# A change to a kernel

A Trainium2 kernel in raw Bass. Each change is traced through the code before it is run; then its result is given, and at the end why.

## The inputs

From the reference program:

~~~python
kernel_name = 'mk_conv_preact_d2_conv_nchw64_r2_238195'
~~~

The reference program's inputs, by name, type and shape:

~~~text
x: float32 [4, 32, 128, 128]
L0_conv_W_in: float32 [255, 32]
L0_conv_W_dw: float32 [85, 1, 3, 3]
L0_conv_fft_weight: float32 [85, 1, 1, 8, 5]
L0_conv_W_out: float32 [32, 85]
L1_conv_W_in: float32 [255, 32]
L1_conv_W_dw: float32 [85, 1, 3, 3]
L1_conv_fft_weight: float32 [85, 1, 1, 8, 5]
L1_conv_W_out: float32 [32, 85]
~~~

## The kernel

This version passes the check below. Parts that the changes do not touch are left out, as marked.

~~~python
from contextlib import ExitStack
import numpy as np
import concourse.bass as bass
import concourse.mybir as mybir
F32 = mybir.dt.float32
F16 = mybir.dt.float16
I32 = mybir.dt.int32
ALU = mybir.AluOpType
ACT = mybir.ActivationFunctionType
AX = mybir.AxisListType
LAYERS = 2
B, C, H, W = 4, 32, 128, 128
HID = 85
P = 8
Q = 4
BW = W // Q
TH, TW = 16, 8
PIX = TH * TW
STRIPS = BW // TW
TPS = H // TH
TPI = STRIPS * TPS
LT = B * TPI
TILES = LAYERS * LT
ALL = LAYERS * B * STRIPS
SC = (H + 2) * TW
SW = H * TW
IW = H * BW
GC = Q * HID
XS = 16.0
WS = 32.0
BS = 256.0
US = 1 / 128
SS = XS * WS
EPS = 1e-5
HI, LO = 0, 1
LEAD = 3
DRAIN = 4
WARM = 32
OUT = 4
KH = P * (P // 2 + 1)
A, BB, T = range(3)
KINDS = 3
GROUPS = [((HI, 0, HI), (HI, 1, HI)),
# ... lines 44 to 46 left out
PASSES = [(A, -1), (A, 0), (A, 1), (BB, -1), (BB, 0), (BB, 1), (T, -1)]
NPASS = len(PASSES)
ORDER = (0, 1, -1)
PROJECTIONS = 3
TAPS = 11
PLACED = PROJECTIONS + TAPS
PAIRS_HI = [(k, q) for k in (0, 1, 3) for q in range(Q)]
PAIRS_LO = [(2, q) for q in range(Q)]
THIRDS = [(k, q) for q in range(Q) for k in range(3)]
PIECES = ((0, 72), (72, H))
FIRST_LOADS = [(PAIRS_HI[0::2], PAIRS_LO[0::2], THIRDS[0::3]), (PAIRS_HI[1::2], PAIRS_LO[1::2], THIRDS[1::3]),
               ([], [], THIRDS[2::3])]
STATS = [(0, 0), (0, 1), (1, 0), (0, 2), (1, 1), (0, 3), (1, 2), (1, 3)]
GATHER = {1: 8, 2: 36, 3: 40, 4: 68, 5: 72, 6: 100, 7: 132}
READ, AGGREGATE = 1, 5
SUMMING = {1: range(8), 2: (17, 21, 24, 25, 29, 32, 33, 37), 3: (49, 53, 56, 57, 61, 64, 65, 69)}
def build(nc, x_in, edges_in, w_raw, w_fft, w_out, basis, inverse, squares, fold, sums, y_out):
    ctx = ExitStack()
    with ctx:
        def sb(name, shape, dt=F32):
            return ctx.enter_context(nc.sbuf_tensor(name, shape, dt))
        def sem(name):
            return ctx.enter_context(nc.semaphore(name))
# ... lines 70 to 73 left out
        parts = [sb(f"parts{i}", [128, 2, 3, SC], F16) for i in range(2)]
        stack = [sb(f"stack{i}", [128, KINDS, Q, SC], F16) for i in range(2)]
        yo = [sb(f"yo{i}", [128, SW]) for i in range(2)]
        edge = [yo[0][:, :].rearrange("p (b s h) -> p b s h", b=B, s=2), edge1]
        bas = sb("bas", [128, 2, 128], F16)
        inv = sb("inv", [128, 2, 128], F16)
        squares_sb = sb("squares_sb", [128, 2, 128])
        id32, same = squares_sb[:, 0, :], squares_sb[:, 1, :]
        own = sb("own", [128, Q])
        apart = sb("apart", [128, Q, 2 * STRIPS * 6])
        fold_sb = sb("fold_sb", [KH, 128])
        raw = [sb(f"raw{i}", [128, 12 * HID]) for i in range(LAYERS)]
        win = [r[:, 0:3 * HID] for r in raw]
        wdw = [r[:, 3 * HID:] for r in raw]
        fft = [sb(f"fft{i}", [KH, HID]) for i in range(LAYERS)]
        vh = sb("vh", [128, 9, HID], F16)
        vl = sb("vl", [128, 9, HID], F16)
        wh = sb("wh", [128, 3 * HID], F16)
# ... lines 92 to 99 left out
        cw = [sb(f"cw{i}", [128, NPASS, HID], F16) for i in range(LAYERS)]
        pw = [sb(f"pw{i}", [128, 2, HID], F16) for i in range(LAYERS)]
# ... lines 102 to 104 left out
        osc = [sb(f"osc{i}", [128, 1]) for i in range(LAYERS)]
        st = [sb(f"st{i}", [128, 2 * STRIPS, 6]) for i in range(LAYERS)]
        gathered = sb("gathered", [128, Q, 2 * STRIPS * 6])
        inside = sb("inside", [128, 2])
        mv = sb("mv", [128, len(STATS), 2])
        ve = sb("ve", [128, 1])
        power = sb("power", [128, 1])
        nr = sb("nr", [128, 3])
        rstd = sb("rstd", [128, len(STATS)])
        rstd_edge = sb("rstd_edge", [128, len(STATS), 2])
        table = sb("table", [128, 1])
        uh = sb("uh", [128, 2, GC], F16)
        ul = sb("ul", [128, 2, GC], F16)
        g = sb("g", [128, 2, GC])
        y32 = sb("y32", [128, 2, GC])
        yh = sb("yh", [128, 2, GC], F16)
        yl = sb("yl", [128, 2, GC], F16)
        f = sb("f", [128, 2, GC])
        ft = sb("ft", [HID, 2 * OUT, Q, 128])
        def bank(name):
            return ctx.enter_context(nc.psum_tensor(name, [128, 512], F32))
        ps_s = [bank("ps_s0"), bank("ps_s1")]
        ps_u = [bank("ps_u0"), bank("ps_u1")]
        ps_g, ps_z, ps_ft, ps_o = (bank(n) for n in ("ps_g", "ps_z", "ps_ft", "ps_o"))
        turned = [ps_g[0:3, 0:128], ps_o[0:3, 0:128]]
        folded = [ps_u[0][:, 0:HID], ps_o[:, 128:128 + HID]]
        everywhere = [ps_z[:, 0:3], ps_o[:, 256:259]]
        s_id = sem("s_id")
        s_basis = sem("s_basis")
# ... lines 134 to 147 left out
        s_weff = sem("s_weff")
        s_chain = sem("s_chain")
        s_projection = sem("s_projection")
        s_taps = sem("s_taps")
# ... lines 152 to 172 left out
        s_xn = sem("s_xn")
        s_xh = sem("s_xh")
        s_xl = sem("s_xl")
        s_stk = [[sem(f"s_stk_{kind}{i}") for kind in ("pairs", "thirds")] for i in range(2)]
        s_first = [[[sem(f"s_first_{by}_{kind}_{i}") for kind in ("pairs", "thirds")] for by in ("sp", "pool", "act")]
                   for i in range(len(PIECES))]
        s_u = sem("s_u")
        s_uh = sem("s_uh")
        s_ul = sem("s_ul")
        s_z = sem("s_z")
        s_y = sem("s_y")
        s_yh = sem("s_yh")
        s_yl = sem("s_yl")
        s_gate = sem("s_gate")
# ... lines 187 to 195 left out
        def need(eng, semaphore, value):
            if value > 0:
                eng.wait_ge(semaphore, value)
        def steps():
            return range(-LEAD, TILES + DRAIN)
        def live(i, offset):
            return 0 <= i + offset < TILES
        def layer(tile):
            return tile // LT
        def place(strip):
            return strip // (B * STRIPS), strip // STRIPS % B, strip % STRIPS
        def staged(i, parts_of_a_strip):
            if i < 0:
                at = 2 * (i + LEAD)
                return 1, [p for p in parts_of_a_strip.values() if at <= p < at + 2 or i == -1 and p > at]
            strip, at = i // TPS + 2, i % TPS
            return strip, [parts_of_a_strip[at]] if at in parts_of_a_strip and strip < ALL else []
        def norms(strip):
            return strip + 3 + 2 * (strip // STRIPS) + (1 if strip % STRIPS < STRIPS - 1 else 2)
        def splits(strip, n):
            return len(ORDER) * (strip + 1) + n + 1
        def load_pair(eng, strip, load, loaded, a=0, z=SC):
            k, q = load
            (part, dx, _), (part2, dx2, _) = GROUPS[k]
            src = parts[strip % 2][C * q:C * q + C, part, dx + 1:dx2 + 2, a:z]
            if dx2 == dx:
                src = src.broadcast_to([C, 2, z - a])
            eng.dma_start(stack[strip % 2][C * k:C * k + C, A:BB + 1, q, a:z], src).then_inc(loaded, 16)
        def load_third(eng, strip, load, loaded, a=0, z=SC):
            k, q = load
            z = min(z, SC - TW * k)
            eng.dma_start(stack[strip % 2][C * k:C * k + C, T, q, a:z],
                          parts[strip % 2][C * q:C * q + C, LO, 0, a + TW * k:z + TW * k]).then_inc(loaded, 16)
        def load_strip(eng, strip):
# ... lines 230 to 237 left out
            for load in PAIRS_LO:
                load_pair(eng, strip, load, s_stk[strip % 2][0])
            eng.wait_ge(s_xl, splits(strip, ORDER.index(-1)))
            for load in THIRDS:
                load_third(eng, strip, load, s_stk[strip % 2][1])
        def load_piece(eng, piece, by):
            (hi, lo, thirds), loaded = FIRST_LOADS[by], s_first[piece][by]
            first, last = PIECES[piece]
            a, z = (TW * (1 + first) if first else 0), (TW * (1 + last) if last < H else SC)
            before = len(ORDER) * piece
            for k in (0, 1, 3):
                _, (_, dx, _) = GROUPS[k]
                eng.wait_ge(s_xh, before + ORDER.index(dx) + 1)
                for load in hi:
                    if load[0] == k:
                        load_pair(eng, 0, load, loaded[0], a, z)
            eng.wait_ge(s_xl, before + ORDER.index(1) + 1)
            for load in lo:
                load_pair(eng, 0, load, loaded[0], a, z)
            eng.wait_ge(s_xl, before + ORDER.index(-1) + 1)
            for load in thirds:
                load_third(eng, 0, load, loaded[1], a - 2 * TW if a else 0, z - 2 * TW if z < SC else SC)
        def store(sp, strip):
            at = (strip - B * STRIPS) * SW
            sp.wait_ge(s_res, (strip + 1) * TPS // OUT)
            sp.dma_start(y_out[:, at:at + SW], yo[strip % 2][:, :]).then_inc(s_out[strip % 2], 16)
        @block.sync
        def _(sp):
# ... lines 266 to 278 left out
            sp.dma_start(raw[1][:, :], w_raw[1]).then_inc(s_w[1], 16)
            sp.dma_start(fft[1][:, :], w_fft[1]).then_inc(s_w[1], 16)
            load_image(1)
            for piece in range(len(PIECES)):
                load_piece(sp, piece, 0)
            for strip in range(1, ALL):
                load_strip(sp, strip)
                if strip == 1:
                    sp.dma_start(edge[0][:, 1:B, :, :], edges_in[:, 1:B, :, :]).then_inc(s_edge_in[1], 16)
                    load_image(2)
                if strip == 4:
# ... lines 290 to 297 left out
        def _(pe):
# ... lines 299 to 306 left out
            def spread_out(l, everywhere):
                pe.wait_ge(s_spread, l + 1)
                mm(everywhere, ones[:, :], spread[:, l, :], start=True, stop=True).then_inc(s_top, 1)
# ... lines 310 to 313 left out
            spread_out(0, everywhere[0])
            pe.wait_ge(s_basis, 32)
            pe.wait_ge(s_wo, 16 * LAYERS)
            pe.wait_ge(s_xl, len(ORDER))
            for k in range(WARM):
                mm(ps_ft[:, 0:256], bas[:, 0, :], inv[:, :, :].rearrange("p a n -> p (a n)"), start=True, stop=True)
            def pixels(kind, i, q, dy, rows=128):
                at = TW * (1 + TH * (i % TPS) + dy)
                return stack[(i // TPS) % 2][0:rows, kind, q, at:at + PIX]
            def conv(i, q):
                w = cw[layer(i)]
                for m, (kind, dy) in enumerate(PASSES):
                    rows = 3 * C if kind == T else 128
                    mm(ps_s[i % 2][:, HID * q:HID * (q + 1)], pixels(kind, i, q, dy, rows), w[0:rows, m, :],
                       start=(q == 0 and m == 0), stop=False)
            def project(bank, which, i, bands):
                for q in bands:
                    t = mm(bank[:, HID * q:HID * (q + 1)], pixels(A, i, q, 0), pw[layer(i)][:, which, :],
                           start=(q == 0), stop=(q == Q - 1))
                return t
            def stacks_loaded(tile, kind):
                def count(loads):
                    return 16 * (len(loads[0] + loads[1]), len(loads[2]))[kind]
                strip = tile // TPS
                if strip == 0:
                    for by, loads in enumerate(FIRST_LOADS):
                        need(pe, s_first[tile // (TPS // 2)][by][kind], count(loads))
                else:
                    pe.wait_ge(s_stk[strip % 2][kind], (strip + 1) // 2 * count((PAIRS_HI, PAIRS_LO, THIRDS)))
            def begins(tile):
                return tile % TPS == 0 or tile == TPS // 2
            def conv_begins(i):
                if begins(i):
                    stacks_loaded(i, 1)
                if i % LT == 0:
                    pe.wait_ge(s_projection, PROJECTIONS * (layer(i) + 1))
                    pe.wait_ge(s_taps, TAPS * (layer(i) + 1))
            for i in steps():
                if i == -1:
                    weights(1, turned[1], folded[1])
                if i == 1:
                    spread_out(1, everywhere[1])
                if i > 0 and live(i, 0):
                    need(pe, s_f, i - 1)
# ... lines 358 to 377 left out
                    o.then_inc(s_o, 1)
                if live(i, 0):
                    need(pe, s_gelu, i)
                    project(ps_g, 1, i, range(Q // 2))
                    if i > 0:
                        conv(i, 1)
                if live(i, 3):
                    if begins(i + 3):
                        stacks_loaded(i + 3, 0)
                    if (i + 3) % LT == 0:
                        pe.wait_ge(s_projection, PROJECTIONS * (layer(i + 3) + 1))
                        pe.wait_ge(s_weff, layer(i + 3) + 1)
                    need(pe, s_uh, i + 2)
                    need(pe, s_ul, i + 2)
                    project(ps_u[(i + 3) % 2], 0, i + 3, range(Q)).then_inc(s_u, 1)
                if live(i, 0):
                    project(ps_g, 1, i, range(Q // 2, Q)).then_inc(s_gate, 1)
                    conv(i, 2)
                if i == -1:
                    conv_begins(0)
                    conv(0, 0)
                    conv(0, 1)
                if live(i, 2):
                    k = i % 2
                    need(pe, s_uh, i + 3)
                    need(pe, s_y, i + 2)
                    mm(ps_z[:, 0:GC], bas[:, 0, :], uh[:, k, :], start=True, stop=False)
                    mm(ps_z[:, 0:GC], bas[:, 1, :], uh[:, k, :], start=False, stop=False)
                    need(pe, s_ul, i + 3)
                    mm(ps_z[:, 0:GC], bas[:, 0, :], ul[:, k, :], start=False, stop=True).then_inc(s_z, 1)
                if live(i, 0):
                    conv(i, 3)
                    s, k = ps_s[i % 2], i % 2
# ... lines 411 to 416 left out
        def _(act):
# ... lines 418 to 420 left out
            def hi_of_projection(l):
                act.wait_ge(s_scaled, l + 1)
                need(act, s_projection, PROJECTIONS * l)
                need(act, s_wl, l)
                nc.scalar.activation(wh[:, :], win[l], ACT.Copy).then_inc(s_wh, 1)
            def hi_of_taps(l):
                act.wait_ge(s_merged, l + 1)
                need(act, s_taps, TAPS * l)
                need(act, s_vl, l)
                nc.scalar.activation(vh[:, :, :].rearrange("p t o -> p (t o)"), wdw[l], ACT.Copy).then_inc(s_vh, 1)
# ... lines 431 to 447 left out
            def placing(l, n):
                if n < PROJECTIONS:
                    projection(l, n)
                elif n < PROJECTIONS + 8:
                    taps(l, (n - PROJECTIONS) // 4, (n - PROJECTIONS) % 4)
                else:
                    third(l, n - PROJECTIONS - 8)
            def hi(strip, dx, rows):
                nc.scalar.activation(
                    parts[strip % 2][:, HI, 1 + dx, TW:TW + SW].rearrange("p (r w) -> p r w", w=TW)[:, rows],
                    xn[:, rows, 1 + dx:1 + dx + TW], ACT.Copy).then_inc(s_xh, 1)
            def hi_part(strip, dx):
                act.wait_ge(s_xn, norms(strip))
                if dx == ORDER[0]:
                    need(act, s_s, (strip - 2) * TPS + 1)
                hi(strip, dx, slice(0, H))
            def hi_piece(piece):
                act.wait_ge(s_xn, 2 * piece + 2)
                for dx in ORDER:
                    hi(0, dx, slice(*PIECES[piece]))
            act.wait_ge(s_table, 1)
            nc.scalar.activation(table[:, :], table[:, :], ACT.Gelu)
            act.wait_ge(s_zero, 4 + LAYERS)
            hi_piece(0)
            hi_of_projection(0)
            hi_of_taps(0)
            hi_piece(1)
            load_piece(act, 0, 2)
            for n in (*range(PROJECTIONS), *range(PLACED - 3, PLACED)):
                placing(0, n)
            load_piece(act, 1, 2)
            for i in steps():
                if i < 0:
                    for part in staged(i, {1: 1, 3: 3, 5: 5})[1]:
                        hi_part(1, ORDER[part // 2])
                if live(i, -2):
                    need(act, s_ftp, i - 1)
                    need(act, s_o, (i - 2 - 2 * OUT) // OUT + 1)
                    nc.scalar.activation(ft[:, (i - 2) % (2 * OUT), :, :].rearrange("p q n -> p (q n)"), ps_ft[0:HID, 0:Q * 128],
                                         ACT.Copy).then_inc(s_ft, 1)
                if live(i, 3):
                    k = (i + 3) % 2
                    need(act, s_u, i + 4)
                    need(act, s_z, i + 2)
                    nc.scalar.activation(uh[:, k, :], ps_u[k][:, 0:GC], ACT.Copy, scale=US).then_inc(s_uh, 1)
                if live(i, 0):
                    need(act, s_gate, i + 1)
                    need(act, s_f, i - 1)
                    nc.scalar.activation(g[:, i % 2, :], ps_g[:, 0:GC], ACT.Gelu,
                                         scale=gsc[layer(i)][:, 0:1]).then_inc(s_gelu, 1)
                if live(i, 2):
                    need(act, s_y, i + 3)
                    need(act, s_s, i + 1)
                    nc.scalar.activation(yh[:, i % 2, :], y32[:, i % 2, :], ACT.Copy).then_inc(s_yh, 1)
                strip, mine = staged(i, {1: 1, 3: 3, 5: 5})
                if i >= 0:
                    for part in mine:
                        hi_part(strip, ORDER[part // 2])
                if i == 54:
                    hi_of_projection(1)
                if i == 58:
                    hi_of_taps(1)
                if 71 <= i <= 120 and i % TPS in (0, TPS - 1):
                    placing(1, 2 * ((i + 1) // TPS - 9) + (i % TPS == 0))
        @block.gpsimd
        def _(pool):
            nc.gpsimd.memset(power[:, :], -0.5).then_inc(s_power, 1)
            pool.wait_ge(s_power, 1)
            nc.gpsimd.memset(edge[1][:, :, :, :], 0.0).then_inc(s_cleared, 1)
            def send(e):
# ... lines 518 to 543 left out
            for piece in range(len(PIECES)):
                load_piece(pool, piece, 1)
            for i in steps():
                if live(i, 2):
                    k = i % 2
                    need(pool, s_s, i + 1)
                    need(pool, s_yh, i + 3)
                    nc.gpsimd.tensor_tensor(yl[:, k, :], y32[:, k, :], yh[:, k, :], ALU.subtract).then_inc(s_yl, 1)
                for e, at in GATHER.items():
                    if i == at:
# ... lines 554 to 566 left out
        def _(dve):
            links = [0]
            v = nc.vector
            def link(ins):
                links[0] += 1
                ins.then_inc(s_chain, 1)
                dve.wait_ge(s_chain, links[0])
# ... lines 574 to 584 left out
            def scales(l):
                dve.wait_ge(s_top, l + 1)
                every = everywhere[l]
                v.tensor_scalar(tops[:, l, 0:1], every[:, 0:1], 1e-30, None, ALU.max)
                link(v.tensor_reduce(tops[:, l, 1:2], every[:, 1:3], AX.X, ALU.max))
                link(v.tensor_scalar(tops[:, l, 1:2], tops[:, l, 1:2], 1e-30, None, ALU.max))
                link(v.tensor_scalar(p2[:, l, :].bitcast(I32), tops[:, l, :].bitcast(I32), 0x7F800000, None,
                                     ALU.bitwise_and))
                link(v.reciprocal(ip2[:, l, :], p2[:, l, :]))
                v.tensor_scalar(gsc[l][:, :], p2[:, l, 0:1], 1.0 / SS, None, ALU.mult)
                v.tensor_scalar(osc[l][:, :], p2[:, l, 0:1], p2[:, l, 1:2], 1.0 / SS, ALU.mult, ALU.mult)
            def scale(l):
                v.tensor_scalar(win[l], win[l], ip2[:, l, 0:1], WS, ALU.mult, ALU.mult).then_inc(s_scaled, 1)
# ... lines 598 to 603 left out
            def lo_of_projection(l):
                dve.wait_ge(s_wh, l + 1)
                need(dve, s_projection, PROJECTIONS * l)
                v.tensor_tensor(wl[:, :], win[l], wh[:, :], ALU.subtract).then_inc(s_wl, 1)
# ... lines 608 to 612 left out
            def spectrum(l):
                dve.wait_ge(s_fold, l + 1)
                v.tensor_scalar(weff[l][:, :], folded[l], ip2[:, l, 1:2], 1.0 / (BS * BS * US),
                                ALU.mult, ALU.mult).then_inc(s_weff, 1)
            def first_taps():
                dve.wait_ge(s_vl, 1)
                for kind in (A, BB):
                    for k in range(4):
                        _, dx, part = GROUPS[k][kind]
                        v.tensor_copy(cw[0][C * k:C * k + C, 3 * kind:3 * kind + 3, :],
                                      (vh, vl)[part][C * k:C * k + C, dx + 1::3, :]).then_inc(s_taps, 1)
            def image_stats(b, n):
                rows = H // (2 * STRIPS)
                if b == 0:
                    dve.wait_ge(s_x0[n // 2], 16)
                elif n == 0:
                    dve.wait_ge(s_x[b], 16)
                    if b == 1:
                        dve.wait_ge(s_apart, 1)
                    else:
                        dve.wait_ge(s_sent, 16 * STATS.index((0, b - 1)))
                last = v.bn_stats(st[0][:, n, :], x[:, b, rows * n:rows * n + rows, :].rearrange("p r w -> p (r w)"))
                if n == 2 * STRIPS - 1:
                    if b == 0:
                        link(last)
                    else:
                        last.then_inc(s_st, 1)
# ... lines 640 to 673 left out
            NORMALIZING = [(aggregate, variance), (refine, refine_more), (inverse_root, edge_root)]
# ... lines 675 to 689 left out
            def norm(strip):
                l, b, _ = place(strip)
                dve.wait_ge(s_norm, STATS.index((l, b)) + 1)
                dve.wait_ge(s_xl, splits(strip - 1, len(ORDER) - 1))
                normalize(strip, slice(0, H))
            def norm_piece(piece):
                dve.wait_ge(s_norm, 1)
                normalize(0, slice(*PIECES[piece]))
            def lo(strip, dx, rows):
                part = parts[strip % 2][:, :, 1 + dx, TW:TW + SW].rearrange("p a (r w) -> p a r w", w=TW)
                v.tensor_tensor(part[:, LO, rows], xn[:, rows, 1 + dx:1 + dx + TW], part[:, HI, rows],
                                ALU.subtract).then_inc(s_xl, 1)
            def lo_part(strip, dx):
                dve.wait_ge(s_xn, norms(strip))
                dve.wait_ge(s_xh, splits(strip, ORDER.index(dx)))
                lo(strip, dx, slice(0, H))
            def lo_piece(piece):
                dve.wait_ge(s_xn, 2 * piece + 2)
                for dx in ORDER:
                    dve.wait_ge(s_xh, len(ORDER) * piece + ORDER.index(dx) + 1)
                    lo(0, dx, slice(*PIECES[piece]))
            v.memset(table[:, :], 0.0).then_inc(s_table, 1)
            v.memset(ones[:, :], 1.0)
            link(v.memset(amax[:, :, :], 0.0))
            for i in range(2):
                v.memset(parts[i][:, :, :, 0:TW], 0.0).then_inc(s_zero, 1)
                v.memset(parts[i][:, :, :, SC - TW:SC], 0.0).then_inc(s_zero, 1)
            for l in range(LAYERS):
# ... lines 718 to 722 left out
            for q in range(Q):
                last = v.memset(own[C * q:C * q + C, q:q + 1], 1.0)
            link(last)
            for n in range(2 * STRIPS):
                image_stats(0, n)
            part_bands()
            maxima(0)
# ... lines 730 to 735 left out
            edge_root(0)
            norm_piece(0)
            scales(0)
            scale(0)
            merge(0)
            lo_piece(0)
            norm_piece(1)
            lo_of_projection(0)
            lo_of_taps(0)
            lo_piece(1)
            first_taps()
            spectrum(0)
            for i in steps():
                if live(i, -1):
                    k = (i - 1) % 2
# ... lines 751 to 769 left out
                def split_beside():
                    strip, mine = staged(i, {0: 0, 2: 2, 4: 4, 6: 6})
                    for part in mine:
                        if part == 0:
                            norm(strip)
                        else:
                            lo_part(strip, ORDER[part // 2 - 1])
                if i >= -1 or i == -LEAD:
                    split_beside()
                if live(i, 3):
                    k = (i + 3) % 2
                    need(dve, s_uh, i + 4)
                    need(dve, s_z, i + 2)
                    v.scalar_tensor_tensor(ul[:, k, :], ps_u[k][:, 0:GC], US, uh[:, k, :],
                                           ALU.mult, ALU.subtract).then_inc(s_ul, 1)
                if live(i, 2):
                    k = i % 2
                    need(dve, s_z, i + 3)
                    need(dve, s_yl, i + 1)
                    v.tensor_tensor(y32[:, k, :].rearrange("p (q o) -> p q o", q=Q),
                                    ps_z[:, 0:GC].rearrange("p (q o) -> p q o", q=Q),
                                    weff[layer(i + 2)][:, None, :].broadcast_to([128, Q, HID]),
                                    ALU.mult).then_inc(s_y, 1)
                if i == -2:
                    split_beside()
                if i == -LEAD:
                    maxima(1)
                if i == -1:
                    turned_maxima(1)
                if i == 2:
                    scales(1)
                    spectrum(1)
                for b, beside in SUMMING.items():
# ... lines 803 to 805 left out
                    if 0 <= i - at - AGGREGATE < len(NORMALIZING):
                        for piece in NORMALIZING[i - at - AGGREGATE]:
                            piece(e)
                for piece, at in ((scale, 53), (merge, 57), (lo_of_projection, 61), (lo_of_taps, 65)):
                    if i == at:
                        piece(1)
def fourier():
# ... lines 813 to 831 left out
def constants():
# ... lines 833 to 839 left out
        hi = m.astype(np.float16)
# ... lines 841 to 845 left out
    return {"basis": np.stack(split(full), 1), "inverse": np.stack(split(full.T), 1), "squares": np.stack([np.eye(128), np.tile(np.eye(C), (Q, Q))], 1).astype(np.float32),
            "fold": fold}
def kernel(**inputs):
# ... lines 849 to 855 left out
    for l in range(LAYERS):
        raw = {k: np.asarray(inputs[f"L{l}_conv_{k}"]) for k in ("W_in", "W_dw", "fft_weight", "W_out")}
        w_in = np.tile(raw["W_in"].T, (Q, 1))
# ... lines 859 to 864 left out
    ap = {k: nc.dram_tensor("in_" + k, a.shape, mybir.dt.from_np(a.dtype), kind="ExternalInput").ap()
          for k, a in arrays.items()}
    y = nc.dram_tensor("out_y", (Q * C, B * IW), F32, kind="ExternalOutput").ap()
    sums = [nc.dram_tensor(f"sums{e}", (128, 2 * STRIPS * 6), F32, kind="Internal").ap() for e in range(len(STATS))]
# ... lines 869 to 874 left out
~~~

## The check

Each version is built for the chip and then run in the instruction-level simulator with its race detector on. The run must end, and the outputs must be finite and agree with the reference within bounds. A version can fail by a data race, a semaphore race, a deadlock, NaN or inf, wrong values, a read of memory that it has not written, or a refusal by the build. The simulator fills memory that was never written with NaN and refuses most reads of bytes that still belong to an earlier tile.

## Change 1, to the kernel above

~~~diff
--- before.py
+++ after.py
@@ -33,10 +33,13 @@
 SS = XS * WS
 EPS = 1e-5
 HI, LO = 0, 1
-LEAD = 3
+LEAD = 2
 DRAIN = 4
-WARM = 32
+WARM = (6, 4, 8, 4, 6)
 OUT = 4
+PAIR, GROUP = 2, 4
+PAIRS, GROUPS_OF_TILES = TILES // PAIR, TILES // GROUP
+SPECTRA = (0, 0, 1)
 KH = P * (P // 2 + 1)
 A, BB, T = range(3)
 KINDS = 3
@@ -54,12 +57,13 @@
 PAIRS_LO = [(2, q) for q in range(Q)]
 THIRDS = [(k, q) for q in range(Q) for k in range(3)]
 PIECES = ((0, 72), (72, H))
-FIRST_LOADS = [(PAIRS_HI[0::2], PAIRS_LO[0::2], THIRDS[0::3]), (PAIRS_HI[1::2], PAIRS_LO[1::2], THIRDS[1::3]),
-               ([], [], THIRDS[2::3])]
+FIRST_LOADS = [[(PAIRS_HI[0::2], PAIRS_LO[0::2], THIRDS[0::3]), (PAIRS_HI[1::2], PAIRS_LO[1::2], THIRDS[1::3]),
+                ([], [], THIRDS[2::3])],
+               [(PAIRS_HI[i::2], PAIRS_LO[i::2], THIRDS[i::2]) for i in range(2)]]
 STATS = [(0, 0), (0, 1), (1, 0), (0, 2), (1, 1), (0, 3), (1, 2), (1, 3)]
 GATHER = {1: 8, 2: 36, 3: 40, 4: 68, 5: 72, 6: 100, 7: 132}
 READ, AGGREGATE = 1, 5
-SUMMING = {1: range(8), 2: (17, 21, 24, 25, 29, 32, 33, 37), 3: (49, 53, 56, 57, 61, 64, 65, 69)}
+SUMMING = {1: range(8), 2: (17, 21, 25, 26, 29, 33, 34, 37), 3: (49, 53, 57, 61, 65, 66, 69, 70)}
 def build(nc, x_in, edges_in, w_raw, w_fft, w_out, basis, inverse, squares, fold, sums, y_out):
     ctx = ExitStack()
     with ctx:
@@ -77,15 +81,16 @@
         edge = [yo[0][:, :].rearrange("p (b s h) -> p b s h", b=B, s=2), edge1]
         bas = sb("bas", [128, 2, 128], F16)
         inv = sb("inv", [128, 2, 128], F16)
+        id16 = sb("id16", [128, 128], F16)
         squares_sb = sb("squares_sb", [128, 2, 128])
         id32, same = squares_sb[:, 0, :], squares_sb[:, 1, :]
         own = sb("own", [128, Q])
-        apart = sb("apart", [128, Q, 2 * STRIPS * 6])
-        fold_sb = sb("fold_sb", [KH, 128])
-        raw = [sb(f"raw{i}", [128, 12 * HID]) for i in range(LAYERS)]
+        turned_results = sb("turned_results", [128, 2 * OUT * Q * 128])
+        raw = [turned_results[:, 0:12 * HID], yo[1][:, 0:12 * HID]]
+        last = turned_results[0:KH, (2 * OUT - 1) * Q * 128:]
+        fold_sb, fft = last[:, 0:128], [last[:, 128 + HID * i:128 + HID * (i + 1)] for i in range(LAYERS)]
         win = [r[:, 0:3 * HID] for r in raw]
         wdw = [r[:, 3 * HID:] for r in raw]
-        fft = [sb(f"fft{i}", [KH, HID]) for i in range(LAYERS)]
         vh = sb("vh", [128, 9, HID], F16)
         vl = sb("vl", [128, 9, HID], F16)
         wh = sb("wh", [128, 3 * HID], F16)
@@ -105,6 +110,7 @@
         osc = [sb(f"osc{i}", [128, 1]) for i in range(LAYERS)]
         st = [sb(f"st{i}", [128, 2 * STRIPS, 6]) for i in range(LAYERS)]
         gathered = sb("gathered", [128, Q, 2 * STRIPS * 6])
+        apart = gathered
         inside = sb("inside", [128, 2])
         mv = sb("mv", [128, len(STATS), 2])
         ve = sb("ve", [128, 1])
@@ -113,21 +119,21 @@
         rstd = sb("rstd", [128, len(STATS)])
         rstd_edge = sb("rstd_edge", [128, len(STATS), 2])
         table = sb("table", [128, 1])
-        uh = sb("uh", [128, 2, GC], F16)
-        ul = sb("ul", [128, 2, GC], F16)
+        xt = sb("xt", [128, PAIR, 2, 128], F16)
+        xf = sb("xf", [128, 2, 2, GROUP * 128], F16)
+        xs = sb("xs", [3 * C, 2, Q, GROUP * 128], F16)
         g = sb("g", [128, 2, GC])
         y32 = sb("y32", [128, 2, GC])
         yh = sb("yh", [128, 2, GC], F16)
         yl = sb("yl", [128, 2, GC], F16)
         f = sb("f", [128, 2, GC])
-        ft = sb("ft", [HID, 2 * OUT, Q, 128])
+        ft = turned_results[0:HID, :].rearrange("p (t q n) -> p t q n", q=Q, n=128)
         def bank(name):
             return ctx.enter_context(nc.psum_tensor(name, [128, 512], F32))
         ps_s = [bank("ps_s0"), bank("ps_s1")]
-        ps_u = [bank("ps_u0"), bank("ps_u1")]
-        ps_g, ps_z, ps_ft, ps_o = (bank(n) for n in ("ps_g", "ps_z", "ps_ft", "ps_o"))
+        ps_xt, ps_x, ps_g, ps_z, ps_ft, ps_o = (bank(n) for n in ("ps_xt", "ps_x", "ps_g", "ps_z", "ps_ft", "ps_o"))
         turned = [ps_g[0:3, 0:128], ps_o[0:3, 0:128]]
-        folded = [ps_u[0][:, 0:HID], ps_o[:, 128:128 + HID]]
+        folded = [ps_z[:, 8:8 + HID], ps_o[:, 128:128 + HID]]
         everywhere = [ps_z[:, 0:3], ps_o[:, 256:259]]
         s_id = sem("s_id")
         s_basis = sem("s_basis")
@@ -176,9 +182,14 @@
         s_stk = [[sem(f"s_stk_{kind}{i}") for kind in ("pairs", "thirds")] for i in range(2)]
         s_first = [[[sem(f"s_first_{by}_{kind}_{i}") for kind in ("pairs", "thirds")] for by in ("sp", "pool", "act")]
                    for i in range(len(PIECES))]
-        s_u = sem("s_u")
-        s_uh = sem("s_uh")
-        s_ul = sem("s_ul")
+        s_id16 = sem("s_id16")
+        s_xt_made = sem("s_xt_made")
+        s_xt = sem("s_xt")
+        s_dft = sem("s_dft")
+        s_xfh = sem("s_xfh")
+        s_xfl = sem("s_xfl")
+        s_xs_first = [[sem(f"s_xs_first_{by}_{h}") for by in ("sp", "pool", "act")] for h in range(2)]
+        s_xs = [sem(f"s_xs{i}") for i in range(2)]
         s_z = sem("s_z")
         s_y = sem("s_y")
         s_yh = sem("s_yh")
@@ -205,9 +216,6 @@
         def place(strip):
             return strip // (B * STRIPS), strip // STRIPS % B, strip % STRIPS
         def staged(i, parts_of_a_strip):
-            if i < 0:
-                at = 2 * (i + LEAD)
-                return 1, [p for p in parts_of_a_strip.values() if at <= p < at + 2 or i == -1 and p > at]
             strip, at = i // TPS + 2, i % TPS
             return strip, [parts_of_a_strip[at]] if at in parts_of_a_strip and strip < ALL else []
         def norms(strip):
@@ -241,7 +249,7 @@
             for load in THIRDS:
                 load_third(eng, strip, load, s_stk[strip % 2][1])
         def load_piece(eng, piece, by):
-            (hi, lo, thirds), loaded = FIRST_LOADS[by], s_first[piece][by]
+            (hi, lo, thirds), loaded = FIRST_LOADS[piece][by], s_first[piece][by]
             first, last = PIECES[piece]
             a, z = (TW * (1 + first) if first else 0), (TW * (1 + last) if last < H else SC)
             before = len(ORDER) * piece
@@ -251,12 +259,30 @@
                 for load in hi:
                     if load[0] == k:
                         load_pair(eng, 0, load, loaded[0], a, z)
+            if piece == 0:
+                for q in range(Q):
+                    load_spectrum(eng, 0, q, s_xs_first[0][by], (by,))
             eng.wait_ge(s_xl, before + ORDER.index(1) + 1)
             for load in lo:
                 load_pair(eng, 0, load, loaded[0], a, z)
             eng.wait_ge(s_xl, before + ORDER.index(-1) + 1)
             for load in thirds:
                 load_third(eng, 0, load, loaded[1], a - 2 * TW if a else 0, z - 2 * TW if z < SC else SC)
+        def turns_at(p):
+            return PAIR * p - 12 if p >= 8 else p - 4
+        def leaves_at(h):
+            return turns_at(2 * h + 1) + 2
+        def loads_at(h, q):
+            return 4 * h - 6 + q if h > 2 else (3, 3, 4, 4)[q]
+        turning = {turns_at(p): p for p in range(4, PAIRS)}
+        transforming = {turns_at(p) + 1: p for p in range(4, PAIRS)}
+        leaving = {leaves_at(h): h for h in range(2, GROUPS_OF_TILES)}
+        def load_spectrum(eng, h, q, loaded, rows=range(3)):
+            need(eng, s_z, GROUP * (h - 1))
+            for k in rows:
+                eng.wait_ge((s_xfh, s_xfl)[SPECTRA[k]], h + 1)
+                eng.dma_start(xs[C * k:C * k + C, h % 2, q, :],
+                              xf[C * q:C * q + C, h % 2, SPECTRA[k], :]).then_inc(loaded, 16)
         def store(sp, strip):
             at = (strip - B * STRIPS) * SW
             sp.wait_ge(s_res, (strip + 1) * TPS // OUT)
@@ -281,6 +307,8 @@
             load_image(1)
             for piece in range(len(PIECES)):
                 load_piece(sp, piece, 0)
+            for q in (0, 1):
+                load_spectrum(sp, 1, q, s_xs_first[1][0])
             for strip in range(1, ALL):
                 load_strip(sp, strip)
                 if strip == 1:
@@ -314,9 +342,37 @@
             spread_out(0, everywhere[0])
             pe.wait_ge(s_basis, 32)
             pe.wait_ge(s_wo, 16 * LAYERS)
-            pe.wait_ge(s_xl, len(ORDER))
-            for k in range(WARM):
-                mm(ps_ft[:, 0:256], bas[:, 0, :], inv[:, :, :].rearrange("p a n -> p (a n)"), start=True, stop=True)
+            pe.wait_ge(s_id16, 1)
+            def warm(n):
+                for _ in range(n):
+                    mm(ps_ft[:, 0:256], bas[:, 0, :], inv[:, :, :].rearrange("p a n -> p (a n)"), start=True, stop=True)
+            def turn(p):
+                strip = PAIR * p // TPS
+                pe.wait_ge(s_xl, (1 if p < 2 else 1 + len(ORDER)) if strip == 0 else splits(strip, 0))
+                need(pe, s_xt, p)
+                for j in range(PAIR):
+                    at = TW + PIX * ((PAIR * p + j) % TPS)
+                    for part in (HI, LO):
+                        col = 128 * (2 * j + part)
+                        m = mm(ps_xt[:, col:col + 128], parts[strip % 2][:, part, 1, at:at + PIX], id16[:, :],
+                               start=True, stop=True)
+                m.then_inc(s_xt_made, 1)
+            def transform(p):
+                pe.wait_ge(s_xt, p + 1)
+                if p % 2 == 0:
+                    need(pe, s_xfh, p // 2)
+                    need(pe, s_xfl, p // 2)
+                for j in range(PAIR):
+                    out = ps_x[:, 128 * ((PAIR * p + j) % GROUP):128 * ((PAIR * p + j) % GROUP) + 128]
+                    mm(out, xt[:, j, HI, :], bas[:, 0, :], start=True, stop=False)
+                    mm(out, xt[:, j, HI, :], bas[:, 1, :], start=False, stop=False)
+                    m = mm(out, xt[:, j, LO, :], bas[:, 0, :], start=False, stop=True)
+                m.then_inc(s_dft, 1)
+            for p in range(4):
+                turn(p)
+                warm(WARM[p])
+                transform(p)
+            warm(WARM[4])
             def pixels(kind, i, q, dy, rows=128):
                 at = TW * (1 + TH * (i % TPS) + dy)
                 return stack[(i // TPS) % 2][0:rows, kind, q, at:at + PIX]
@@ -326,17 +382,26 @@
                     rows = 3 * C if kind == T else 128
                     mm(ps_s[i % 2][:, HID * q:HID * (q + 1)], pixels(kind, i, q, dy, rows), w[0:rows, m, :],
                        start=(q == 0 and m == 0), stop=False)
-            def project(bank, which, i, bands):
+            def gate(i, bands):
                 for q in bands:
-                    t = mm(bank[:, HID * q:HID * (q + 1)], pixels(A, i, q, 0), pw[layer(i)][:, which, :],
+                    t = mm(ps_g[:, HID * q:HID * (q + 1)], pixels(A, i, q, 0), pw[layer(i)][:, 1, :],
                            start=(q == 0), stop=(q == Q - 1))
                 return t
+            def spectra_loaded(h):
+                if h == 0:
+                    for by in range(3):
+                        pe.wait_ge(s_xs_first[0][by], 16 * Q)
+                elif h == 1:
+                    for by in range(2):
+                        pe.wait_ge(s_xs_first[1][by], 16 * 2 * 3)
+                else:
+                    pe.wait_ge(s_xs[h % 2], 16 * 3 * Q * (h // 2))
             def stacks_loaded(tile, kind):
                 def count(loads):
                     return 16 * (len(loads[0] + loads[1]), len(loads[2]))[kind]
                 strip = tile // TPS
                 if strip == 0:
-                    for by, loads in enumerate(FIRST_LOADS):
+                    for by, loads in enumerate(FIRST_LOADS[tile // (TPS // 2)]):
                         need(pe, s_first[tile // (TPS // 2)][by][kind], count(loads))
                 else:
                     pe.wait_ge(s_stk[strip % 2][kind], (strip + 1) // 2 * count((PAIRS_HI, PAIRS_LO, THIRDS)))
@@ -344,14 +409,15 @@
                 return tile % TPS == 0 or tile == TPS // 2
             def conv_begins(i):
                 if begins(i):
+                    stacks_loaded(i, 0)
                     stacks_loaded(i, 1)
                 if i % LT == 0:
                     pe.wait_ge(s_projection, PROJECTIONS * (layer(i) + 1))
                     pe.wait_ge(s_taps, TAPS * (layer(i) + 1))
             for i in steps():
-                if i == -1:
+                if i == 3:
                     weights(1, turned[1], folded[1])
-                if i == 1:
+                if i == 4:
                     spread_out(1, everywhere[1])
                 if i > 0 and live(i, 0):
                     need(pe, s_f, i - 1)
@@ -378,33 +444,32 @@
                     o.then_inc(s_o, 1)
                 if live(i, 0):
                     need(pe, s_gelu, i)
-                    project(ps_g, 1, i, range(Q // 2))
+                    gate(i, range(Q // 2))
                     if i > 0:
                         conv(i, 1)
-                if live(i, 3):
-                    if begins(i + 3):
-                        stacks_loaded(i + 3, 0)
-                    if (i + 3) % LT == 0:
-                        pe.wait_ge(s_projection, PROJECTIONS * (layer(i + 3) + 1))
-                        pe.wait_ge(s_weff, layer(i + 3) + 1)
-                    need(pe, s_uh, i + 2)
-                    need(pe, s_ul, i + 2)
-                    project(ps_u[(i + 3) % 2], 0, i + 3, range(Q)).then_inc(s_u, 1)
+                if i in turning:
+                    turn(turning[i])
                 if live(i, 0):
-                    project(ps_g, 1, i, range(Q // 2, Q)).then_inc(s_gate, 1)
+                    gate(i, range(Q // 2, Q)).then_inc(s_gate, 1)
                     conv(i, 2)
                 if i == -1:
                     conv_begins(0)
                     conv(0, 0)
                     conv(0, 1)
                 if live(i, 2):
-                    k = i % 2
-                    need(pe, s_uh, i + 3)
+                    if (i + 2) % LT == 0:
+                        pe.wait_ge(s_projection, PROJECTIONS * (layer(i + 2) + 1))
+                        pe.wait_ge(s_weff, layer(i + 2) + 1)
+                    if (i + 2) % GROUP == 0:
+                        spectra_loaded((i + 2) // GROUP)
                     need(pe, s_y, i + 2)
-                    mm(ps_z[:, 0:GC], bas[:, 0, :], uh[:, k, :], start=True, stop=False)
-                    mm(ps_z[:, 0:GC], bas[:, 1, :], uh[:, k, :], start=False, stop=False)
-                    need(pe, s_ul, i + 3)
-                    mm(ps_z[:, 0:GC], bas[:, 0, :], ul[:, k, :], start=False, stop=True).then_inc(s_z, 1)
+                    col = 128 * ((i + 2) % GROUP)
+                    for q in range(Q):
+                        z = mm(ps_z[:, HID * q:HID * (q + 1)], xs[:, (i + 2) // GROUP % 2, q, col:col + 128],
+                               pw[layer(i + 2)][0:3 * C, 0, :], start=(q == 0), stop=(q == Q - 1))
+                    z.then_inc(s_z, 1)
+                if i in transforming:
+                    transform(transforming[i])
                 if live(i, 0):
                     conv(i, 3)
                     s, k = ps_s[i % 2], i % 2
@@ -461,54 +526,70 @@
                 if dx == ORDER[0]:
                     need(act, s_s, (strip - 2) * TPS + 1)
                 hi(strip, dx, slice(0, H))
-            def hi_piece(piece):
-                act.wait_ge(s_xn, 2 * piece + 2)
-                for dx in ORDER:
-                    hi(0, dx, slice(*PIECES[piece]))
             act.wait_ge(s_table, 1)
             nc.scalar.activation(table[:, :], table[:, :], ACT.Gelu)
             act.wait_ge(s_zero, 4 + LAYERS)
-            hi_piece(0)
+            def turned_over(p):
+                act.wait_ge(s_xt_made, p + 1)
+                need(act, s_dft, p)
+                nc.scalar.activation(xt[:, :, :, :].rearrange("p a b n -> p (a b n)"), ps_xt[:, :],
+                                     ACT.Copy).then_inc(s_xt, 1)
+            def hi_of_spectrum(h):
+                act.wait_ge(s_dft, 2 * h + 2)
+                need(act, s_z, GROUP * (h - 2) + 1)
+                nc.scalar.activation(xf[:, h % 2, 0, :], ps_x[:, :], ACT.Copy, scale=US).then_inc(s_xfh, 1)
+            act.wait_ge(s_xn, 2)
+            hi(0, ORDER[0], slice(*PIECES[0]))
+            hi(0, ORDER[1], slice(*PIECES[0]))
+            turned_over(0)
             hi_of_projection(0)
+            hi(0, ORDER[2], slice(*PIECES[0]))
+            turned_over(1)
             hi_of_taps(0)
-            hi_piece(1)
+            hi_of_spectrum(0)
+            for n in range(PROJECTIONS):
+                placing(0, n)
+            act.wait_ge(s_xn, 4)
+            hi(0, ORDER[0], slice(*PIECES[1]))
             load_piece(act, 0, 2)
-            for n in (*range(PROJECTIONS), *range(PLACED - 3, PLACED)):
+            turned_over(2)
+            for n in (6, 10, 11, 12, 13):
                 placing(0, n)
-            load_piece(act, 1, 2)
+            turned_over(3)
+            hi(0, ORDER[1], slice(*PIECES[1]))
+            hi_of_spectrum(1)
+            hi(0, ORDER[2], slice(*PIECES[1]))
             for i in steps():
-                if i < 0:
-                    for part in staged(i, {1: 1, 3: 3, 5: 5})[1]:
-                        hi_part(1, ORDER[part // 2])
+                if i in leaving:
+                    hi_of_spectrum(leaving[i])
                 if live(i, -2):
                     need(act, s_ftp, i - 1)
                     need(act, s_o, (i - 2 - 2 * OUT) // OUT + 1)
                     nc.scalar.activation(ft[:, (i - 2) % (2 * OUT), :, :].rearrange("p q n -> p (q n)"), ps_ft[0:HID, 0:Q * 128],
                                          ACT.Copy).then_inc(s_ft, 1)
-                if live(i, 3):
-                    k = (i + 3) % 2
-                    need(act, s_u, i + 4)
-                    need(act, s_z, i + 2)
-                    nc.scalar.activation(uh[:, k, :], ps_u[k][:, 0:GC], ACT.Copy, scale=US).then_inc(s_uh, 1)
                 if live(i, 0):
                     need(act, s_gate, i + 1)
                     need(act, s_f, i - 1)
                     nc.scalar.activation(g[:, i % 2, :], ps_g[:, 0:GC], ACT.Gelu,
                                          scale=gsc[layer(i)][:, 0:1]).then_inc(s_gelu, 1)
+                if i in turning:
+                    turned_over(turning[i])
                 if live(i, 2):
                     need(act, s_y, i + 3)
                     need(act, s_s, i + 1)
                     nc.scalar.activation(yh[:, i % 2, :], y32[:, i % 2, :], ACT.Copy).then_inc(s_yh, 1)
+                if i <= 0:
+                    hi_part(1, ORDER[i + LEAD])
                 strip, mine = staged(i, {1: 1, 3: 3, 5: 5})
                 if i >= 0:
                     for part in mine:
                         hi_part(strip, ORDER[part // 2])
                 if i == 54:
                     hi_of_projection(1)
-                if i == 58:
+                if i == 55:
                     hi_of_taps(1)
-                if 71 <= i <= 120 and i % TPS in (0, TPS - 1):
-                    placing(1, 2 * ((i + 1) // TPS - 9) + (i % TPS == 0))
+                if 70 <= i <= 119 and i % TPS in (TPS - 2, TPS - 1):
+                    placing(1, 2 * ((i + 2) // TPS - 9) + (i % TPS == TPS - 1))
         @block.gpsimd
         def _(pool):
             nc.gpsimd.memset(power[:, :], -0.5).then_inc(s_power, 1)
@@ -544,6 +625,12 @@
             for piece in range(len(PIECES)):
                 load_piece(pool, piece, 1)
             for i in steps():
+                if i in (-1, 0):
+                    load_spectrum(pool, 1, i + 3, s_xs_first[1][1])
+                for h in ((i + 3) // GROUP, (i + 6) // GROUP):
+                    for q in range(Q):
+                        if 2 <= h < GROUPS_OF_TILES and loads_at(h, q) == i:
+                            load_spectrum(pool, h, q, s_xs[h % 2])
                 if live(i, 2):
                     k = i % 2
                     need(pool, s_s, i + 1)
@@ -616,11 +703,12 @@
                                 ALU.mult, ALU.mult).then_inc(s_weff, 1)
             def first_taps():
                 dve.wait_ge(s_vl, 1)
-                for kind in (A, BB):
-                    for k in range(4):
-                        _, dx, part = GROUPS[k][kind]
-                        v.tensor_copy(cw[0][C * k:C * k + C, 3 * kind:3 * kind + 3, :],
-                                      (vh, vl)[part][C * k:C * k + C, dx + 1::3, :]).then_inc(s_taps, 1)
+                for part, groups in ((vh, slice(0, 3 * C)), (vl, slice(C, 2 * C))):
+                    last = v.tensor_copy(cw[0][groups, 0:6, :].rearrange("p (k t) o -> p k t o", k=2),
+                                         part[groups, :, :].rearrange("p (t d) o -> p d t o", d=3)[:, 1:3, :, :])
+                    if part is vh:
+                        link(last)
+                last.then_inc(s_taps, 6)
             def image_stats(b, n):
                 rows = H // (2 * STRIPS)
                 if b == 0:
@@ -703,11 +791,15 @@
                 dve.wait_ge(s_xn, norms(strip))
                 dve.wait_ge(s_xh, splits(strip, ORDER.index(dx)))
                 lo(strip, dx, slice(0, H))
-            def lo_piece(piece):
+            def lo_piece(piece, *shifts):
                 dve.wait_ge(s_xn, 2 * piece + 2)
-                for dx in ORDER:
+                for dx in shifts:
                     dve.wait_ge(s_xh, len(ORDER) * piece + ORDER.index(dx) + 1)
                     lo(0, dx, slice(*PIECES[piece]))
+            def lo_of_spectrum(h):
+                dve.wait_ge(s_xfh, h + 1)
+                v.scalar_tensor_tensor(xf[:, h % 2, 1, :], ps_x[:, :], US, xf[:, h % 2, 0, :],
+                                       ALU.mult, ALU.subtract).then_inc(s_xfl, 1)
             v.memset(table[:, :], 0.0).then_inc(s_table, 1)
             v.memset(ones[:, :], 1.0)
             link(v.memset(amax[:, :, :], 0.0))
@@ -723,6 +815,8 @@
             for q in range(Q):
                 last = v.memset(own[C * q:C * q + C, q:q + 1], 1.0)
             link(last)
+            dve.wait_ge(s_id, 16)
+            v.tensor_copy(id16[:, :], id32).then_inc(s_id16, 1)
             for n in range(2 * STRIPS):
                 image_stats(0, n)
             part_bands()
@@ -736,15 +830,18 @@
             edge_root(0)
             norm_piece(0)
             scales(0)
+            lo_piece(0, ORDER[0])
             scale(0)
+            lo_piece(0, ORDER[1])
             merge(0)
-            lo_piece(0)
+            lo_of_projection(0)
+            lo_piece(0, ORDER[2])
+            lo_of_spectrum(0)
             norm_piece(1)
-            lo_of_projection(0)
+            lo_piece(1, ORDER[0])
+            spectrum(0)
             lo_of_taps(0)
-            lo_piece(1)
             first_taps()
-            spectrum(0)
             for i in steps():
                 if live(i, -1):
                     k = (i - 1) % 2
@@ -774,14 +871,10 @@
                             norm(strip)
                         else:
                             lo_part(strip, ORDER[part // 2 - 1])
-                if i >= -1 or i == -LEAD:
+                if i == 0:
+                    lo_part(1, ORDER[2])
+                if i >= 0:
                     split_beside()
-                if live(i, 3):
-                    k = (i + 3) % 2
-                    need(dve, s_uh, i + 4)
-                    need(dve, s_z, i + 2)
-                    v.scalar_tensor_tensor(ul[:, k, :], ps_u[k][:, 0:GC], US, uh[:, k, :],
-                                           ALU.mult, ALU.subtract).then_inc(s_ul, 1)
                 if live(i, 2):
                     k = i % 2
                     need(dve, s_z, i + 3)
@@ -791,12 +884,19 @@
                                     weff[layer(i + 2)][:, None, :].broadcast_to([128, Q, HID]),
                                     ALU.mult).then_inc(s_y, 1)
                 if i == -2:
-                    split_beside()
-                if i == -LEAD:
+                    lo_of_spectrum(1)
+                    lo_piece(1, *ORDER[1:])
+                    norm(1)
+                if i == -1:
+                    lo_part(1, ORDER[0])
+                    lo_part(1, ORDER[1])
+                if i in leaving:
+                    lo_of_spectrum(leaving[i])
+                if i == 1:
                     maxima(1)
-                if i == -1:
+                if i == 3:
                     turned_maxima(1)
-                if i == 2:
+                if i == 5:
                     scales(1)
                     spectrum(1)
                 for b, beside in SUMMING.items():
@@ -806,7 +906,7 @@
                     if 0 <= i - at - AGGREGATE < len(NORMALIZING):
                         for piece in NORMALIZING[i - at - AGGREGATE]:
                             piece(e)
-                for piece, at in ((scale, 53), (merge, 57), (lo_of_projection, 61), (lo_of_taps, 65)):
+                for piece, at in ((scale, 50), (merge, 54), (lo_of_projection, 58), (lo_of_taps, 62)):
                     if i == at:
                         piece(1)
 def fourier():
~~~

### Trace

1. The diff, in order.
   - Constants: LEAD 3→2, WARM a tuple, PAIR=2, GROUP=4, SPECTRA. FIRST_LOADS is now per piece; piece 1 has only two issuers. SUMMING steps move.
   - SBUF: id16, xt, xf, xs added; uh, ul removed. raw[0], fold_sb and fft lie in turned_results (also ft), raw[1] in yo[1], apart in gathered.
   - PSUM: ps_u0/1 become ps_xt and ps_x; folded[0] moves to ps_z.
   - Semaphores: s_u, s_uh, s_ul out; s_id16, s_xt_made, s_xt, s_dft, s_xfh, s_xfl, s_xs_first, s_xs in.
   - DMA queues: load_spectrum on SP, Pool and ACT.
   - PE: turn/transform replace project; `stacks_loaded(i, 0)` moves into conv_begins; weights(1) and spread_out(1) move to steps 3 and 4.
   - ACT and DVE: prologue reordered, uh/ul removed, first_taps uses two copies, layer-1 pieces shift.

2. Space. Added bytes per partition: 256 + 1024 + 4096 + 8192 = 13568. Removed: uh and ul 2720, apart 768, fold_sb 512, raw 8160, fft 680, together 12840. The growth is 728 bytes. PSUM remains eight banks.

3. Overlays. ft slot 0 occupies columns 0:512 and slot 1 columns 512:1024, over raw[0] (1020 columns). Its first ft write is ACT step 2, behind tile 0's whole chain, which needs layer 0's weights. Slot 7 holds fold_sb and fft (298 of 512 columns); it is written at step 9, while weights(1) runs at PE step 3, and s_ftp orders the two. raw[1] is last read at step 62, and stores from yo start at strip 16. These close as printed.

4. First transforms. Is `turn(p)` for p=0,1 covered by s_xl≥1? Tiles 0 to 3 use image rows 0:64, inside piece (0,72). p=2,3 wait for s_xl≥4, which is piece 1, shift 0. DVE's order gives 1, 2, 3 for piece 0 and 4 for the first shift of piece 1, so the count means what it should. turned_over(p) waits s_xt_made p+1 and s_dft p; transform(2) waits s_xfh≥1 and s_xfl≥1 before it overwrites ps_x. ACT and DVE read ps_x one after the other, through s_xfh.

5. Does the prologue deadlock? ACT's load_piece(0,2) waits s_xfl≥1, from lo_of_spectrum(0). That needs s_xfh≥1, which ACT issued earlier, and s_dft≥2 from PE transforms 0 and 1, whose turns need s_xl≥1. ACT's shift 0 of piece 1 gives s_xh=4 before that load, so DVE reaches lo_of_taps. No cycle is found in the printed lines.

6. xs and its counts. h=0: each issuer loads one row group for four q, 64 = `16 * Q`. h=1: SP and Pool load two q each, six DMAs, 96. Later h: 12 DMAs, 192 per use of the parity. Reuse of xs[h%2] waits s_z≥4(h-1), which is the end of group h-2. The z product uses K=96 with spectra hi, hi, lo, and the PE operands are legal fp16 SBUF.

7. first_taps. vh goes to partitions 0:96, then, after a link, vl to 32:64. The increment is 6; ACT places n = 6, 10, 11, 12, 13, five more, total 11 = TAPS. The hidden GROUPS lines are not needed for this count.

8. ps_o. scales(1) and spectrum(1) now read it at DVE step 5. The first output matmul into ps_o is in a partly omitted block; if it falls at PE step 6, s_f≥5 comes from early in DVE step 5, before those reads. Its place cannot be read from the page, so this stays open.

9. Removed waits. Which order did the project block supply? Before, PE step 1 ran `stacks_loaded(i + 3, 0)` for tile 4, the first tile of piece 1, and then incremented s_u to 5. ACT step 1 ran `need(act, s_u, i + 4)`, value 5, for uh before its hi_part of strip 2. So ACT knew that the pair loads of piece 1 out of parts[0] had landed.

10. What orders that now? staged(1, {1: 1, ...}) gives strip 2, part 1, so ACT step 1 runs hi_part(2, 0). It writes `parts[strip % 2][:, HI, 1 + dx, ...]`, that is parts[0], HI, index 1, all 128 rows. Its printed waits are s_xn≥norms(2)=6 and s_s≥(2-2)*8+1=1.

11. Does s_s≥1 cover piece 1? Tile 0's conv waits `s_first[tile // (TPS // 2)]`, index 0, so piece 0 only. Piece 1 is waited at tile 4, by conv_begins(4), now the only place for pairs. Even called a step early, that is PE step 3. s_s≥1 comes at PE step 0.

12. Readers at stake: load_piece(1) on SP and Pool runs load_pair for k=0 (and the other HI groups), source parts[0], HI, index dx+1 on, rows from 72. k=0 has dx 0 and 1, so it reads index 1. The DMA issue waits only for s_xh; its completion increments s_first[1][0 or 1][0].

13. Could another chain supply completion by ACT step 1? ACT's step-1 waits are s_gate≥2, s_xt_made through p=5, s_y≥4 and s_s≥2. Gate tiles 0 and 1 lie in piece 0. Turns read parts[1]. z of tiles 0 to 3 waits s_xs_first[0]. spectra_loaded(1) is met at PE step 2, and waits other semaphores. s_yl shows that Pool issued its loads, not that they landed. norm(2) waits s_xl≥6, s_norm and whatever normalize hides; s_xl=6 is DVE work, not stack completion.

14. LO side: thirds read LO index 0, rewritten in DVE step 6, when f of tile 5 is done and tile 4's waits are passed. That closes for the thirds.

15. Weighing. The aliases, counts and prologue close. The stack loads of piece 1 out of parts[0] and ACT's strip-2 rewrite of the same HI bytes are left without a wait, since the removed s_u chain carried it. Timing may let the DMAs finish early, but no semaphore says so, and the race detector is expected to report it. ps_o at step 5/6 is a second, open risk of the same kind. Forecast: a data race.

Verdict before the run: it fails with a data race (chance of passing: 24 in 100).

### Result

The version deadlocked.

~~~text
DeadlockException: Deadlock detected!
simulate(): machine quiescent with 15 timeline(s) still parked — deadlock:
  Core 0: ACT waits for DVE, DVE waits for ACT.
  Core 0: ACT is stuck at I-16459 (EventSemaphore, just before kernel.py:580): s_y (Sem183) is 2 and must be >= 3. DVE I-22803 (TensorTensor, kernel.py:882) would add 1, but comes 4 instructions after I-22797, where DVE is stuck; 253 more instructions would add to it.
  Core 0: DVE is stuck at I-22797 (TensorTensor, kernel.py:788): s_xh (Sem150) is 8 and must be >= 9. ACT I-16462 (Activation, kernel.py:521) would add 1, but comes 2 instructions after I-16459, where ACT is stuck; 90 more instructions would add to it.
  Core 0: PL is stuck at I-19627 (TensorTensor, kernel.py:638): s_yh (Sem184) is 2 and must be >= 3. ACT I-16460 (Activation, kernel.py:580) would add 1, but comes 1 instruction after I-16459, where ACT is stuck; 253 more instructions wou
~~~

## Trying a fix

ACT parks in step 0 at s_y 2, needing 3, before yh. DVE parks in lo_part(1, ORDER[2]), s_xh 8, needing 9. The ninth increment is ACT's step-0 hi_part, which the change put after yh; DVE's third y32 follows its lo_part. Pool only waits for that yh; the message is cut there. hi_part must precede yh: on DVE, norm(2) needs s_xl 9, so moving lo_part would drag split_beside along.

Two faults lie beyond. At Pool step 4h-3 both tuple entries equal h, so q=3 loads twice: 15 DMAs against the counted 12. One quotient, (i + 6) // GROUP, reaches every load. Trace steps 9 to 13 name the other: hi_part(2, 0) needs piece 1's pair loads landed, so ACT waits their semaphores.

~~~diff
--- before.py
+++ after.py
@@ -526,4 +526,7 @@
                 if dx == ORDER[0]:
                     need(act, s_s, (strip - 2) * TPS + 1)
+                    if strip == 2:
+                        for by, loads in enumerate(FIRST_LOADS[1]):
+                            act.wait_ge(s_first[1][by][0], 16 * len(loads[0] + loads[1]))
                 hi(strip, dx, slice(0, H))
             act.wait_ge(s_table, 1)
@@ -575,10 +578,10 @@
                 if i in turning:
                     turned_over(turning[i])
+                if i <= 0:
+                    hi_part(1, ORDER[i + LEAD])
                 if live(i, 2):
                     need(act, s_y, i + 3)
                     need(act, s_s, i + 1)
                     nc.scalar.activation(yh[:, i % 2, :], y32[:, i % 2, :], ACT.Copy).then_inc(s_yh, 1)
-                if i <= 0:
-                    hi_part(1, ORDER[i + LEAD])
                 strip, mine = staged(i, {1: 1, 3: 3, 5: 5})
                 if i >= 0:
@@ -628,5 +631,5 @@
                 if i in (-1, 0):
                     load_spectrum(pool, 1, i + 3, s_xs_first[1][1])
-                for h in ((i + 3) // GROUP, (i + 6) // GROUP):
+                for h in ((i + 6) // GROUP,):
                     for q in range(Q):
                         if 2 <= h < GROUPS_OF_TILES and loads_at(h, q) == i:
~~~

The moved hi_part waits only for s_xn 5, which DVE gives in step -2 after a y32 that needs no later yh, so no new cycle forms. The added waits count 8 DMAs, 128, for each of two issuers, all issued before step 1. Each group then makes 12 spectrum DMAs, 192. No space is added. The open risk is ps_o, read by DVE at step 5, against an output matmul whose place is not printed. Chance of passing: 66 in 100.

The patched version passed the check.

The run confirms that the patched version passes the check; no chip ran it. It does not test the hunks singly: neither the doubled loads nor the pair-load race was seen in a run, so both rest on the code. The patch cures the deadlock and keeps the change; strip 2's rewrite again waits for piece 1's pair loads, as it did through s_u before the change. "At Pool step 4h-3 both tuple entries equal h, so q=3 loads twice" holds for h > 2 only.

## Why change 1 failed

In the kernel before the change ACT issued the start-up `hi_part` at the top of each step below 0, ahead of any s_y wait of that step. The deciding rule comes from the code: two in-order engines deadlock when each waits for an increment that the other has placed behind its own wait. The Trainium skill's page on debugging hangs names unsatisfiable semaphore waits as a cause of hangs.

On a chip. The Trainium skill's TensorE page calls the ACT and DVE queues strict FIFO, so a chip would hang too.

For the doubled loads, an increment beyond those that a wait counts is safe when it is ordered after the wait, or after the counted increments. The surplus DMAs were ordered after neither.

The trace in hindsight. Step 5 walked the prologue only and closed with "No cycle is found in the printed lines"; no step ran ACT and DVE side by side through steps -2, -1 and 0.

Step 6 is false in "Later h: 12 DMAs". For h > 2 `loads_at(h, 3)` is 4h - 3, where both entries of the tuple equal h, so a use made 240 increments against the 192 that `spectra_loaded` expects. The first such step is 9, which the failing run never reached. Step 15's statement that the counts close is false for the same reason.

Step 13 miscounts one wait: `norm(2)` waits `splits(1, 2)` = 9 on s_xl, not 6. That is still DVE work. The step also leaves out s_dft >= 5, for which `turned_over(5)` waits; `transform(4)` gives it at PE step 1, before any PE wait for piece 1's pairs, so the argument there does not change.

The race of steps 9 to 13 was neither shown nor refuted: the failing run stopped in step 0, before ACT's rewrite of parts[0] in step 1, and the patched version adds the missing wait. The risk on ps_o in step 8 did not show: the patched version leaves those reads at DVE step 5 and passes.

To carry over. When a change reorders waits or increments on in-order engines, write out each engine's waits and increments in printed order for every step that the change touches, the start-up steps included, and check for a cycle. When a loop visits a tuple of computed indices, check whether two of them coincide.
